# A change to a kernel

A Trainium2 kernel in raw Bass. Each change is traced through the code before it is run; then its result is given, and at the end why.

## The inputs

The reference program's inputs, by name, type and shape:

~~~text
x: float32 [4, 512, 512]
ctx_2048: float32 [4, 1601, 512]
g_xattn: float32 [1]
g_ffn: float32 [1]
L0_ffn_w_gate: float32 [512, 2048]
L0_ffn_w_up: float32 [512, 2048]
L0_ffn_w_down: float32 [2048, 512]
~~~

## The kernel

This version passes the check below. Parts that the changes do not touch are left out, as marked.

~~~python
from contextlib import ExitStack
import concourse.bass as bass
from concourse import mybir
F32 = mybir.dt.float32
F32R = mybir.dt.float32r
BF16 = mybir.dt.bfloat16
F16 = mybir.dt.float16
U32 = mybir.dt.uint32
ALU = mybir.AluOpType
ACT = mybir.ActivationFunctionType
AX = mybir.AxisListType
P = 128
HEADS = 16
HD = 32
EPS = 1e-5
MASKED = -1e30
S_BANKS = 2
M_BANKS = 3
P_RING = 8
def gated_cross_attention_ffn(nc, x, ctx_kv, g_xattn, g_ffn, w_gate, w_up, w_down, out):
    B, SQ, D = x.shape
    SK = ctx_kv.shape[1]
    INNER = w_gate.shape[1]
    QT = SQ // P
    HG = P // HD
    G = D // P
    UNITS = B * G
    KT = -(-SK // P)
    KLAST = SK - (KT - 1) * P
    SHIFT = SK - SQ
    SKP = SK + SK % 2
    SCALE = float(HD) ** -0.5
    VW = HD + 1
# ... lines 34 to 37 left out
    MASKW = P + 2
# ... lines 39 to 52 left out
    CHUNKS = [(t, a, w) for t in range(QT) for a, w in max_chunks(t)]
    NCH = len(CHUNKS)
    PER_T = [len(max_chunks(t)) for t in range(QT)]
    EXPS = 2 * KT
    GROUPS = -(-KT // 4)
    TG = GROUPS + 1
# ... lines 59 to 63 left out
    with ExitStack() as outer:
        def sem(name):
            return outer.enter_context(nc.semaphore(name))
        def keep(name, shape, dt=F32):
            return outer.enter_context(nc.sbuf_tensor(name, shape, dt))
        x_sb = keep("x_sb", [P, UNITS, QT, P])
# ... lines 70 to 122 stand in the diff
            if kind < 2:
                w = (w_gate, w_up)[kind].rearrange("(c p) n -> p c n", p=P)
                src = w[:, 2 * half:2 * half + 2, SQ * j:SQ * j + SQ]
            else:
                src = w_down[SQ * j:SQ * j + SQ, :].rearrange("(p m) d -> p m d", m=M)[:, 2 * half:2 * half + 2, :]
            sp.dma_start(dst, src).then_inc(w_loaded[q % 3], 16)
        with ExitStack() as ctx:
            def sb(name, shape, dt=F32):
                return ctx.enter_context(nc.sbuf_tensor(name, shape, dt))
            def pb(name, shape, dt=F32):
                return ctx.enter_context(nc.psum_tensor(name, shape, dt))
            kv_sb = sb("kv_sb", [P, 2, KT, P])
            v_ones = sb("v_ones", [P, 2, KT, HG, VW + 1])
            kT_hi = sb("kT_hi", [P, SKP], F32R)
            kT_lo = sb("kT_lo", [P, SKP], F32R)
            qT_hi = sb("qT_hi", [P, SQ], F32R)
            qT_lo = sb("qT_lo", [P, SQ], F32R)
            k_stack = sb("k_stack", [3 * HD + 1, 4 * 2, SKP], F32R)
            q_stack = sb("q_stack", [3 * HD + 1, 4 * 2, SQ], F32R)
            xq = sb("xq", [P, 2, QT, P])
            probs = sb("probs", [P, P_RING, SQ])
            oT = sb("oT", [64 + VW, 2, SQ])
            ident_b = sb("ident_b", [P, P], BF16)
            mask_k = sb("mask_k", [P, MASKW], BF16)
            mask_q = sb("mask_q", [P, P], BF16)
            mean_u = sb("mean_u", [P, UNITS, QT])
            rstd_u = sb("rstd_u", [P, UNITS, QT])
            max_part = sb("max_part", [P, 2, 2, NCH])
# ... lines 151 to 157 stand in the diff
            ps_max = [pb(f"ps_max{i}", [P, 512]) for i in range(M_BANKS)]
            ps_s = [pb(f"ps_s{i}", [P, 512]) for i in range(S_BANKS)]
            ps_o = pb("ps_o", [P, 512])
            ps_t = pb("ps_t", [P, 512])
            ps_m = pb("ps_m", [P, 512])
            consts_zero = sem("consts_zero")
# ... lines 164 to 167 left out
            unit_stats = sem("unit_stats")
            xq_ready = sem("xq_ready")
            t_ready = sem("t_ready")
            hi_ready = sem("hi_ready")
            lo_ready = sem("lo_ready")
            stack_loaded = [sem(f"stack_loaded{i}") for i in range(4)]
            scan_loaded = sem("scan_loaded")
            scan_read = sem("scan_read")
            amax_ready = sem("amax_ready")
# ... lines 177 to 179 left out
            max_read = sem("max_read")
# ... lines 181 to 183 left out
            s_ready = sem("s_ready")
            exp_done = sem("exp_done")
            pv_done = sem("pv_done")
# ... lines 187 to 192 left out
            def all_periods(eng, period):
                period(0, 0, True, 2)
                with eng.Fori(0, LOOPS) as it:
                    for c in range(1, 4):
                        period(it, c, True, 2)
# ... lines 198 to 207 stand in the diff
                return n * p + last + 1 + M_BANKS
# ... lines 209 to 214 left out
            def _(sp):
# ... lines 216 to 218 left out
                def load_kv(b, g, par):
# ... lines 220 to 223 left out
                    sp.dma_start(kv_sb[0:KLAST, par, KT - 1, :], src[(KT - 1) * P:SK, :]
                                 ).then_inc(kv_loaded[par], 16)
                def load_x(b):
                    for g in range(G):
# ... lines 228 to 234 stand in the diff
                        sp.dma_start(w_raw[:, i, :], src[n]).then_inc(scan_loaded, 16)
                def fill_stacks(v, par, r):
# ... lines 237 to 261 left out
                def period(it, c, more, left):
                    par, r = c // 2, c % 2
# ... lines 264 to 270 stand in the diff
                        if c == 1:
                            load_kv((it + 1) // 2, 2 * ((it + 1) % 2) + 1, 1)
                        else:
# ... lines 274 to 280 stand in the diff
            @block.gpsimd
# ... lines 282 to 293 stand in the diff
                                       base=0, pattern=[[-1, P]], channel_multiplier=1)
                pool.affine_select(out=mask_k[:, :], in_=mask_k[:, :], compare_op=ALU.is_gt, fill=MASKED,
# ... lines 296 to 301 stand in the diff
                        pool.wait_ge(pv_done, 2 * EXPS * (v - 1) + P_RING)
                    pool.sem_inc(pool_passed, 1)
                    pool.tensor_copy(v_ones[:, par, 0:KT - 1, :, 0:HD],
                                     kv_sb[:, par, 0:KT - 1, :].rearrange("p t (h d) -> p t h d", h=HG)
                                     ).then_inc(v_ready, 1)
# ... lines 307 to 312 stand in the diff
                    if c == 0 or (c == 2 and more):
                        copy_v(2 * it + par + 1, it + 1 + par, 1 - par)
# ... lines 315 to 318 left out
            @block.scalar
# ... lines 320 to 335 stand in the diff
                                   ACT.Copy).then_inc(row_copied, 1)
                def copy_o(p, c):
                    act.wait_ge(pv_done, EXPS * (p + 1) + P_RING)
                    act.wait_ge(ot_ready, p + 1)
# ... lines 340 to 364 stand in the diff
                                copy_o(p - 1, (c + 3) % 4)
# ... lines 366 to 376 left out
            def _(dve):
# ... lines 378 to 406 stand in the diff
                    dve.wait_ge(max_scored, 2 * NCH * p + i + 1)
                    dve.tensor_reduce(max_part[:, c % 2, hh, n:n + 1], ps_max[i % M_BANKS][:, 0:CHUNKS[n][2]],
                                      AX.X, ALU.max).then_inc(max_read, 1)
# ... lines 410 to 418 left out
                def add_attention(p, c, u):
# ... lines 420 to 423 left out
                    for hh in range(2):
                        last = dve.scalar_tensor_tensor(
                            att[:, :, hh, :], o[:, :, 64 * hh:64 * hh + HD], tanhs[:, 0:1],
                            den_inv[:, :, hh:hh + 1].to_broadcast([P, QT, HD]), ALU.mult, ALU.mult)
                    last.then_inc(tail_chain, 1)
                    dve.wait_ge(tail_chain, 2 * p + 2)
# ... lines 430 to 455 stand in the diff
                    dve.wait_ge(scale_chain, 1)
# ... lines 457 to 462 left out
                    dve.reciprocal(w_scale[:, :], inv_scale[:, :]).then_inc(scale_chain, 1)
# ... lines 464 to 476 stand in the diff
                        for chunk in chunks_at(p, c, kt, left):
                            read_max(*chunk)
                        if kt == 2:
                            prev = 2 * it - 1 if c == 0 else 2 * it + (c - 1) // 2
                            if not (isinstance(p, int) and p == 0):
# ... lines 482 to 489 stand in the diff
            def _(pe):
                pe.sem_inc(pv_done, P_RING)
                pe.sem_inc(ot_ready, 2)
# ... lines 493 to 509 stand in the diff
                    t, a, w = CHUNKS[n]
                    bank = ps_max[i % M_BANKS]
                    pe.wait_ge(max_read, max_reads_before(p, i))
# ... lines 513 to 519 left out
                def max_row(p, c, hh):
                    pe.wait_ge(neg_ready, 2 * (p + 1))
                    for t in range(QT):
# ... lines 523 to 537 stand in the diff
                    K, q0, e = key_rows(kt), q_start(kt), 2 * kt + hh
                    pe.wait_ge(exp_done, EXPS * p + e + 1 + S_BANKS)
# ... lines 540 to 546 left out
                def turn_o(p, c):
# ... lines 548 to 551 left out
                    last.then_inc(ot_ready, 1)
                for i in range(TG):
                    turn(0, 1, 0, i)
# ... lines 555 to 565 stand in the diff
                    first = isinstance(p, int) and p == 0
                    if left == 2:
                        if first:
                            pe.wait_ge(stack_loaded[1], 16 * STACK_DMAS)
                        else:
                            pe.wait_ge(stack_loaded[(c + 2) % 4], 16 * STACK_DMAS * (it + 1 + c // 2))
                    for kt in range(KT):
                        chunks = chunks_at(p, c, kt, left)
# ... lines 574 to 585 stand in the diff
                            turn_o(p - 1, (c + 3) % 4)
# ... lines 587 to 608 left out
        with ExitStack() as ctx:
            def sb(name, shape, dt=F32):
                return ctx.enter_context(nc.sbuf_tensor(name, shape, dt))
# ... lines 612 to 618 left out
            xn = sb("xn", [P, QT, G, P])
            xT_hi = sb("xT_hi", [P, G, SQ], F16)
            xT_lo = sb("xT_lo", [P, G, SQ], F16)
# ... lines 622 to 636 left out
            factors = sem("factors")
            xn_ready = sem("xn_ready")
            xt_turned = sem("xt_turned")
            xt_hi_ready = sem("xt_hi_ready")
            xt_lo_ready = sem("xt_lo_ready")
# ... lines 642 to 644 left out
            silu_ready = sem("silu_ready")
            hid_ready = sem("hid_ready")
# ... lines 647 to 654 left out
            y_ready = sem("y_ready")
# ... lines 656 to 662 stand in the diff
                return kind, *(w[:, j, 2 * half:2 * half + 2, :] for w in (wd_hi, wd_lo))
            def raw(q):
# ... lines 665 to 675 stand in the diff
                    load_piece(sp, q)
# ... lines 677 to 686 left out
            def _(act):
                def split(q):
# ... lines 689 to 703 stand in the diff
                        s = i % 2
                        act.wait_ge(gate_ready, n + 1)
                        if not (first and i < 2):
# ... lines 707 to 715 stand in the diff
                        act.activation(mag[:, i % M, :], hid[:, s, :], ACT.Abs).then_inc(mag_ready, 1)
                        act.activation(hid_hi[:, i % M, :], hid[:, s, :], ACT.Copy).then_inc(hid_hi_ready, 1)
# ... lines 718 to 739 stand in the diff
                    dve.scalar_tensor_tensor(lo, raw(q), w_scale[:, kind:kind + 1], hi, ALU.mult, ALU.subtract
                                             ).then_inc(w_rest, 1)
                def select(k):
                    dve.wait_ge(mag_ready, M * (k + 1))
                    dve.tensor_tensor(beats[:, 0:3, :], mag[:, 0:3, :], mag[:, 1:4, :], ALU.is_ge)
                    dve.tensor_tensor(beats[:, 3:5, :], mag[:, 0:2, :], mag[:, 2:4, :], ALU.is_ge)
                    dve.tensor_tensor(beats[:, 5, :], mag[:, 0, :], mag[:, 3, :], ALU.is_ge
                                      ).then_inc(beats_ready, 1)
                    dve.wait_ge(beats_ready, k + 1)
                    dve.tensor_tensor(wins[:, 0:2, :], beats[:, 0:2, :], beats[:, 3:5, :], ALU.add)
                    dve.tensor_tensor(wins[:, 2, :], beats[:, 2, :], beats[:, 3, :], ALU.subtract)
                    dve.tensor_tensor(wins[:, 3, :], beats[:, 2, :], beats[:, 4, :], ALU.add
                                      ).then_inc(wins_ready, 1)
                    dve.wait_ge(wins_ready, 3 * k + 1)
                    dve.tensor_tensor(wins[:, 1:3, :], wins[:, 1:3, :], beats[:, 0:2, :], ALU.subtract)
                    dve.tensor_tensor(wins[:, 0, :], wins[:, 0, :], beats[:, 5, :], ALU.add)
                    dve.tensor_tensor(wins[:, 3, :], wins[:, 3, :], beats[:, 5, :], ALU.add
                                      ).then_inc(wins_ready, 1)
                    dve.wait_ge(wins_ready, 3 * k + 2)
                    for m, (least, op) in enumerate(((1.5, ALU.is_gt), (0.5, ALU.is_gt), (-0.5, ALU.is_gt),
                                                     (1.5, ALU.is_lt))):
                        last = dve.tensor_scalar(wins[:, m, :], wins[:, m, :], least, None, op)
                    last.then_inc(wins_ready, 1)
                    dve.wait_ge(wins_ready, 3 * k + 3)
                    dve.wait_ge(hid_lo_ready, M * (k + 1))
                    if not (isinstance(k, int) and k == 0):
                        dve.wait_ge(kept_used, k)
# ... lines 767 to 788 stand in the diff
                        s = i % 2
                        dve.wait_ge(tanh_done, n + 1)
                        dve.scalar_tensor_tensor(silu[:, s, :], silu[:, s, :], 1.0, ps_g[s][:, :],
                                                 ALU.add, ALU.mult).then_inc(silu_ready, 1)
                        dve.wait_ge(silu_ready, n + 1)
                        dve.wait_ge(up_ready, n + 1)
                        if not (first and i < 2):
# ... lines 796 to 816 stand in the diff
                                  0.5 / (X_SCALE * X_SCALE * HID_SCALE), ALU.mult, ALU.mult).then_inc(factors, 1)
# ... lines 818 to 835 stand in the diff
                                last = pe.matmul(ps_d[t][:, :], a[:, m, rows], w[:, j, m, :],
                                                 start=(j == 0 and m == 0 and n == 0),
                                                 stop=(j == JB - 1 and m == M - 1 and n == 2))
                        if j == JB - 1:
                            last.then_inc(down_ready, 1)
                        elif t == QT - 1:
# ... lines 842 to 881 stand in the diff
def kernel(**inputs):
# ... lines 883 to 897 left out
~~~

## The check

Each version is built for the chip and then run in the instruction-level simulator with its race detector on. The run must end, and the outputs must be finite and agree with the reference within bounds. A version can fail by a data race, a semaphore race, a deadlock, NaN or inf, wrong values, a read of memory that it has not written, or a refusal by the build. The simulator fills memory that was never written with NaN and refuses most reads of bytes that still belong to an earlier tile.

## Change 1, to the kernel above

~~~diff
--- before.py
+++ after.py
@@ -70,53 +70,59 @@
         ident = keep("ident", [P, P])
         gates = keep("gates", [P, 2])
         tanhs = keep("tanhs", [P, 2])
-        stats = keep("stats", [P, B * QT, 6])
-        mv = keep("mv", [P, B * QT, 2])
-        var = keep("var", [P, B * QT])
-        root = keep("root", [P, B * QT])
-        rstd = keep("rstd", [P, B * QT])
-        tmp_s = keep("tmp_s", [P, B * QT])
+        stats = keep("stats", [P, QT, 6])
+        mv = keep("mv", [P, QT, 2])
+        var = keep("var", [P, QT])
+        root = keep("root", [P, QT])
+        tmp_s = keep("tmp_s", [P, QT])
+        mean = keep("mean", [P, B, QT])
+        rstd = keep("rstd", [P, B, QT])
         w_raw = keep("w_raw", [P, 3, SCAN])
         inv_scale = keep("inv_scale", [P, 3])
         w_scale = keep("w_scale", [P, 3])
         w_loaded = [sem(f"w_loaded{i}") for i in range(3)]
         ln_chain = sem("ln_chain")
-        root_ready = sem("root_ready")
+        rstd_ready = sem("rstd_ready")
         gates_loaded = sem("gates_loaded")
         tanh_ready = sem("tanh_ready")
         x_loaded = [sem("x_loaded_first"), sem("x_loaded_rest")]
         sp_passed = sem("sp_passed")
         pool_passed = sem("pool_passed")
-        def norm_stats(dve, turn, b0, b1):
-            done = [turn * 8]
-            n0, n1 = QT * b0, QT * b1
-            s = slice(n0, n1)
+        dve_passed = sem("dve_passed")
+        NORM_LINKS = 14
+        def norm_stats(dve, turn, b):
+            done = [NORM_LINKS * turn]
+            v, y, t = (w[:, :] for w in (var, root, tmp_s))
             def link(ins):
                 ins.then_inc(ln_chain, 1)
                 done[0] += 1
                 dve.wait_ge(ln_chain, done[0])
-            for n in range(n0, n1):
-                last = dve.bn_stats(stats[:, n, :], x_sb[:, G * (n // QT):G * (n // QT) + G, n % QT, :])
+            for n in range(QT):
+                xs = x_sb[:, :, n, :].rearrange("p (b g) d -> p b g d", b=B)[:, b]
+                last = dve.bn_stats(stats[:, n, :], xs)
             link(last)
-            for n in range(n0, n1):
+            dve.sem_inc(dve_passed, 1)
+            for n in range(QT):
                 last = dve.bn_aggr(mv[:, n, :], stats[:, n, :])
             link(last)
-            link(dve.tensor_scalar(var[:, s], mv[:, s, 1], EPS, None, ALU.add))
-            dve.wait_ge(root_ready, turn + 1)
-            link(dve.reciprocal(rstd[:, s], root[:, s]))
-            link(dve.tensor_tensor(tmp_s[:, s], rstd[:, s], rstd[:, s], ALU.mult))
-            link(dve.scalar_tensor_tensor(tmp_s[:, s], tmp_s[:, s], -0.5, var[:, s], ALU.mult, ALU.mult))
-            link(dve.scalar_tensor_tensor(root[:, s], tmp_s[:, s], 1.5, rstd[:, s], ALU.add, ALU.mult))
-            link(dve.tensor_copy(rstd[:, s], root[:, s]))
-        def norm_root(act, turn, b0, b1):
-            act.wait_ge(ln_chain, 8 * turn + 3)
-            act.activation(root[:, QT * b0:QT * b1], var[:, QT * b0:QT * b1], ACT.Sqrt).then_inc(root_ready, 1)
+            dve.tensor_copy(mean[:, b, :], mv[:, :, 0])
+            link(dve.tensor_scalar(v, mv[:, :, 1], EPS, None, ALU.add))
+            link(dve.reciprocal(t, v))
+            link(dve.tensor_scalar(t.bitcast(U32), t.bitcast(U32), 1, None, ALU.logical_shift_right))
+            link(dve.tensor_scalar(y, t, 0.97 * 2.0 ** 63.5, None, ALU.mult))
+            for step in range(3):
+                link(dve.tensor_tensor(t, y, y, ALU.mult))
+                link(dve.scalar_tensor_tensor(t, t, -0.5, v, ALU.mult, ALU.mult))
+                if step < 2:
+                    link(dve.scalar_tensor_tensor(y, t, 1.5, y, ALU.add, ALU.mult))
+            dve.scalar_tensor_tensor(rstd[:, b, :], t, 1.5, y, ALU.add, ALU.mult).then_inc(rstd_ready, 1)
         JB = INNER // SQ
         M = 4
         PIECES = 6 * JB
+        ORDER = [(0, 0), (0, 1), *((j - k // 2, k) for j in range(1, JB) for k in range(3)), (JB - 1, 2)]
         w_rest = sem("w_rest")
         def load_piece(sp, q):
-            j, kind, half = q // 6, q % 6 // 2, q % 2
+            j, kind, half = *ORDER[q // 2], q % 2
             if q >= 3:
                 sp.wait_ge(w_rest, q - 2)
             dst = w_raw[:, q % 3, :].rearrange("p (a n) -> p a n", a=2)
@@ -151,7 +157,7 @@
             neg_max = sb("neg_max", [P, 2, 2, QT], BF16)
             den_inv = sb("den_inv", [P, QT, 2])
             att = sb("att", [P, QT, 2, HD])
-            amax_part = sb("amax_part", [P, 3, 8])
+            amax_part = sb("amax_part", [P, 3, 8, 1])
             amax = sb("amax", [P, 3])
             amax_all = sb("amax_all", [P, 3])
             pow2 = sb("pow2", [P, 3])
@@ -198,10 +204,17 @@
                     period(it + 1, 0, True, 2)
                 for c in range(1, 4):
                     period(LOOPS, c, False, 3 - c)
+            CUTS = [0, 2, 4, 5, 8, 11, 14, 17, 19, 21, 23, 24, 25, 26]
             def chunks_at(p, c, kt, left):
                 if isinstance(p, int) and p == 0:
                     return [(1 + i // (2 * NCH), 1 + i // (2 * NCH), i % (2 * NCH)) for i in range(4 * kt, 4 * kt + 4)]
-                return [(p + 2, (c + 2) % 4, i) for i in (2 * kt, 2 * kt + 1)] if left == 2 else []
+                return [(p + 2, (c + 2) % 4, i) for i in range(CUTS[kt], CUTS[kt + 1])] if left == 2 else []
+            def score_bank(kt, hh, left):
+                return ps_s[hh] if left == 2 or (kt + left) % 2 == 1 else ps_max[hh]
+            START_BANKS = [ps_t, ps_m, ps_s[0], ps_s[1], ps_t]
+            START_CHUNKS = {14: 0, 17: 1, 20: 2, 22: 3, 24: 4}
+            def turn_bank(v, i):
+                return START_BANKS[i] if isinstance(v, int) and v < 2 else ps_t
             def max_reads_before(p, i):
                 n = 2 * NCH
                 last = i - M_BANKS if i >= M_BANKS else (n - 1 - (n - 1 - i) % M_BANKS) - n
@@ -228,7 +241,7 @@
                         sp.dma_start(x_sb[:, b * G + g, :, :], x_v[:, b, g]).then_inc(x_loaded[min(b, 1)], 16)
                 def scan_weights(n):
                     if not (isinstance(n, int) and n == 0):
-                        sp.wait_ge(scan_read, n)
+                        sp.wait_ge(scan_read, 3 * n)
                         sp.sem_inc(sp_passed, 1)
                     for i, w in enumerate((w_gate, w_up, w_down)):
                         src = w.rearrange("a n -> (a n)").rearrange("(p n k) -> n p k", p=P, k=SCAN)
@@ -264,7 +277,7 @@
                     u = 2 * it + par
                     if r == 0 and (more or c == 0):
                         fill_stacks(u + 1, 1 - par, 1)
-                    if c == 0:
+                    if c == 1:
                         scan_weights(it)
                     if r == 1 and more:
                         free_kv(u + 1)
@@ -274,7 +287,7 @@
                             load_kv(((it + 2) // 2) % B, 2 * ((it + 2) % 2), 0)
                         fill_stacks(u + 2, par, 0)
                 all_periods(sp, period)
-                sp.wait_ge(scan_read, 8)
+                sp.wait_ge(scan_read, 24)
                 for q in range(3):
                     load_piece(sp, q)
                 sp.wait_ge(kv_loaded[0], 32 * (UNITS // 2 + 1))
@@ -282,12 +295,10 @@
             def _(pool):
                 pool.memset(ident[:, :], 0.0)
                 pool.memset(ident_b[:, :], 0.0)
-                pool.memset(mask_k[:, :], 0.0)
-                pool.memset(mask_q[:, :], 0.0)
-                pool.memset(v_ones[:, :, :, :, :], 1.0)
                 pool.memset(kT_hi[:, SK:SKP].bitcast(F32), 0.0)
                 pool.memset(kT_lo[:, SK:SKP].bitcast(F32), 0.0)
-                pool.memset(oT[:, :, :], 0.0).then_inc(consts_zero, 1)
+                pool.memset(mask_k[:, :], 0.0)
+                pool.memset(mask_q[:, :], 0.0).then_inc(consts_zero, 1)
                 pool.wait_ge(consts_zero, 1)
                 for m in (ident, ident_b):
                     pool.affine_select(out=m[:, :], in_=m[:, :], compare_op=ALU.not_equal, fill=1.0,
@@ -296,6 +307,8 @@
                                    base=0, pattern=[[1, MASKW]], channel_multiplier=-1)
                 pool.affine_select(out=mask_q[:, :], in_=mask_q[:, :], compare_op=ALU.is_gt, fill=MASKED,
                                    base=0, pattern=[[-1, P]], channel_multiplier=1).then_inc(consts_ready, 1)
+                pool.memset(v_ones[:, :, :, :, :], 1.0)
+                pool.memset(oT[:, :, :], 0.0).then_inc(consts_zero, 1)
                 def copy_v(v, loads, par):
                     pool.wait_ge(kv_loaded[par], 32 * loads)
                     if not (isinstance(v, int) and v < 2):
@@ -307,6 +320,7 @@
                     pool.tensor_copy(v_ones[0:KLAST, par, KT - 1, :, 0:HD],
                                      kv_sb[0:KLAST, par, KT - 1, :].rearrange("p (h d) -> p h d", h=HG)
                                      ).then_inc(v_ready, 1)
+                pool.wait_ge(consts_zero, 2)
                 copy_v(0, 1, 0)
                 def period(it, c, more, left):
                     par = c // 2
@@ -320,16 +334,15 @@
             def _(act):
                 act.sem_inc(exp_done, S_BANKS)
                 act.sem_inc(o_copied, 1)
-                norm_root(act, 0, 0, 1)
                 act.wait_ge(gates_loaded, 32)
                 act.activation(tanhs[:, :], gates[:, :], ACT.Tanh).then_inc(tanh_ready, 1)
                 def round_hi(v, i):
                     act.wait_ge(t_ready, TG * v + i + 1)
                     if i < GROUPS:
                         w = min(512, SK - 512 * i)
-                        act.activation(kT_hi[:, 512 * i:512 * i + w], ps_t[:, 0:w], ACT.Copy).then_inc(hi_ready, 1)
+                        act.activation(kT_hi[:, 512 * i:512 * i + w], turn_bank(v, i)[:, 0:w], ACT.Copy).then_inc(hi_ready, 1)
                     else:
-                        act.activation(qT_hi[:, :], ps_t[:, :], ACT.Copy).then_inc(hi_ready, 1)
+                        act.activation(qT_hi[:, :], turn_bank(v, i)[:, :], ACT.Copy).then_inc(hi_ready, 1)
                 def copy_row(p, c, hh):
                     act.wait_ge(row_ready, 2 * p + hh + 1)
                     act.activation(q_stack[3 * HD:3 * HD + 1, 2 * c + hh, :], ps_m[3 * HD:3 * HD + 1, :],
@@ -340,25 +353,22 @@
                     act.activation(oT[:, c % 2, :], ps_o[0:64 + VW, :], ACT.Copy).then_inc(o_copied, 1)
                 for i in range(TG):
                     round_hi(0, i)
-                for hh in range(2):
-                    copy_row(0, 0, hh)
                 for i in (0, 1):
                     act.wait_ge(stack_loaded[i], 16 * STACK_DMAS)
                 for i in range(TG):
                     round_hi(1, i)
-                norm_root(act, 1, 1, B)
+                for hh in range(2):
+                    copy_row(0, 0, hh)
                 def period(it, c, more, left):
                     p = 4 * it + c
                     u = 2 * it + c // 2
-                    if c == 2 and not more:
-                        norm_root(act, 2, 0, B - 1)
                     for kt in range(KT):
                         K, w = key_rows(kt), SQ - q_start(kt)
                         for hh in range(2):
                             e = 2 * kt + hh
                             act.wait_ge(s_ready, EXPS * p + e + 1)
                             act.wait_ge(pv_done, EXPS * p + e + 1)
-                            act.activation(probs[0:K, (EXPS * c + e) % P_RING, 0:w], ps_s[hh][0:K, 0:w],
+                            act.activation(probs[0:K, (EXPS * c + e) % P_RING, 0:w], score_bank(kt, hh, left)[0:K, 0:w],
                                            ACT.Exp, scale=SCALE).then_inc(exp_done, 1)
                         if kt == 0:
                             if not (isinstance(p, int) and p == 0):
@@ -378,29 +388,27 @@
                 dve.sem_inc(max_read, M_BANKS)
                 dve.memset(ps_o[:, :], 0.0)
                 dve.memset(k_stack[3 * HD:3 * HD + 1, :, :].bitcast(F32), 1.0).then_inc(ones_row, 1)
-                def unit_norms(turn, b0, b1):
-                    for dst, src in ((mean_u, mv[:, :, 0]), (rstd_u, rstd[:, :])):
+                def unit_norms(turn, b):
+                    dve.wait_ge(rstd_ready, turn + 1)
+                    for dst, src in ((mean_u, mean), (rstd_u, rstd)):
                         dve.tensor_copy(
-                            dst[:, :, :].rearrange("p (b g) t -> p b g t", b=B)[:, b0:b1],
-                            src.rearrange("p (b t) -> p b t", b=B)[:, b0:b1].unsqueeze(2).to_broadcast(
-                                [P, b1 - b0, G, QT])).then_inc(unit_stats, 1)
-                    dve.wait_ge(unit_stats, 2 * (turn + 1))
-                dve.wait_ge(x_loaded[0], 16 * G)
-                norm_stats(dve, 0, 0, 1)
-                unit_norms(0, 0, 1)
-                def norm_q(u, par):
-                    for t in range(QT):
-                        last = dve.tensor_scalar(xq[:, par, t, :], x_sb[:, u, t, :], mean_u[:, u, t:t + 1],
-                                                 rstd_u[:, u, t:t + 1], ALU.subtract, ALU.mult)
-                    last.then_inc(xq_ready, 1)
+                            dst[:, :, :].rearrange("p (b g) t -> p b g t", b=B)[:, b],
+                            src[:, b, :].unsqueeze(1).to_broadcast([P, G, QT])
+                            ).then_inc(unit_stats, 1)
+                def norm_q(v, par, tiles):
+                    for t in tiles:
+                        last = dve.tensor_scalar(xq[:, par, t, :], x_sb[:, v, t, :], mean_u[:, v, t:t + 1],
+                                                 rstd_u[:, v, t:t + 1], ALU.subtract, ALU.mult)
+                    if QT - 1 in tiles:
+                        last.then_inc(xq_ready, 1)
                 def rest_lo(v, i):
                     dve.wait_ge(hi_ready, TG * v + i + 1)
                     if i < GROUPS:
                         s = slice(512 * i, min(SK, 512 * i + 512))
-                        dve.tensor_tensor(kT_lo[:, s], ps_t[:, 0:s.stop - s.start], kT_hi[:, s].bitcast(F32),
+                        dve.tensor_tensor(kT_lo[:, s], turn_bank(v, i)[:, 0:s.stop - s.start], kT_hi[:, s].bitcast(F32),
                                           ALU.subtract).then_inc(lo_ready, 1)
                     else:
-                        dve.tensor_tensor(qT_lo[:, :], ps_t[:, :], qT_hi[:, :].bitcast(F32),
+                        dve.tensor_tensor(qT_lo[:, :], turn_bank(v, i)[:, :], qT_hi[:, :].bitcast(F32),
                                           ALU.subtract).then_inc(lo_ready, 1)
                 def read_max(p, c, i):
                     hh, n = i // NCH, i % NCH
@@ -430,26 +438,30 @@
                     xs = x_sb[:, u, :, 64 * (c % 2):64 * (c % 2) + 64]
                     dve.tensor_tensor(xs, xs, att[:, :, :, :].rearrange("p t h d -> p t (h d)"),
                                       ALU.add).then_inc(x_added, 1)
-                norm_q(0, 0)
-                for i in range(TG):
+                for i in range(GROUPS):
                     rest_lo(0, i)
+                dve.wait_ge(x_loaded[0], 16 * G)
+                norm_stats(dve, 0, 0)
+                unit_norms(0, 0)
+                dve.wait_ge(unit_stats, 2)
+                norm_q(0, 0, range(QT))
+                rest_lo(0, GROUPS)
                 for i in range(2 * NCH):
                     read_max(0, 0, i)
+                    if i < QT:
+                        norm_q(1, 1, (i,))
+                    if i in START_CHUNKS:
+                        rest_lo(1, START_CHUNKS[i])
                 join_max(0, 0)
-                norm_q(1, 1)
-                for i in range(TG):
-                    rest_lo(1, i)
-                dve.wait_ge(x_loaded[1], 16 * G * (B - 1))
-                norm_stats(dve, 1, 1, B)
-                unit_norms(1, 1, B)
                 dve.wait_ge(tanh_ready, 1)
-                def read_scan(n):
+                NORM_STEPS = [4, 6, 7, 9]
+                def read_scan(n, i):
                     dve.wait_ge(scan_loaded, 48 * (n + 1))
-                    dve.tensor_reduce(amax_part[:, :, n], w_raw[:, :, :], AX.X, ALU.max,
+                    dve.tensor_reduce(amax_part[:, i, n, :], w_raw[:, i, :], AX.X, ALU.max,
                                       apply_absolute_value=True).then_inc(scan_read, 1)
                 def join_scans():
-                    dve.wait_ge(scan_read, 8)
-                    dve.tensor_reduce(amax[:, :], amax_part[:, :, :], AX.X, ALU.max).then_inc(amax_ready, 1)
+                    dve.wait_ge(scan_read, 24)
+                    dve.tensor_reduce(amax[:, :], amax_part[:, :, :, 0], AX.X, ALU.max).then_inc(amax_ready, 1)
                 def weight_scales():
                     dve.wait_ge(amax_shared, 1)
                     dve.tensor_scalar(amax[:, :], amax_all[:, :], 1e-30, None, ALU.max).then_inc(scale_chain, 1)
@@ -464,13 +476,11 @@
                 def period(it, c, more, left):
                     p = 4 * it + c
                     u = 2 * it + c // 2
-                    if c % 2 == 1 and more:
-                        norm_q(u + 2, c // 2)
-                    if c == 1 and not more:
+                    if c == 2 and not more:
                         join_scans()
-                    if c == 2 and not more:
+                    if c == 3 and not more:
                         weight_scales()
-                        norm_stats(dve, 2, 0, B - 1)
+                        norm_stats(dve, LOOPS + 1, B - 2)
                     for kt in range(KT):
                         if left and kt == join_step(p):
                             join_max(p + 1, (c + 1) % 4)
@@ -482,8 +492,16 @@
                                 add_attention(p - 1, (c + 3) % 4, prev)
                         if more and kt in TURN_STEPS[c % 2]:
                             rest_lo(u + 2, TURN_STEPS[c % 2][kt])
-                        if c == 0 and kt == 8:
-                            read_scan(it)
+                        if c % 2 == 0 and more and kt in NORM_STEPS:
+                            if kt == NORM_STEPS[0]:
+                                dve.wait_ge(unit_stats, 2 * ((it + 1) // 2 + 1) if not isinstance(it, int) else 2)
+                            norm_q((u + 2) % UNITS, c // 2, (NORM_STEPS.index(kt),))
+                        if c == 1 and kt in (6, 8, 10):
+                            read_scan(it, (6, 8, 10).index(kt))
+                        if c == 3 and more and kt == 8:
+                            dve.wait_ge(x_loaded[1], 16 * G * (B - 1))
+                            norm_stats(dve, it + 1, (it + 1) % B)
+                            unit_norms(it + 1, (it + 1) % B)
                 all_periods(dve, period)
                 add_attention(4 * LOOPS + 3, 3, 2 * LOOPS + 1)
             @block.tensor
@@ -493,17 +511,21 @@
                 pe.wait_ge(consts_ready, 1)
                 pe.wait_ge(ones_row, 1)
                 def turn(v, loads, par, i):
-                    pe.wait_ge(lo_ready, TG * v + i)
+                    bank = turn_bank(v, i)
+                    if not (isinstance(v, int) and v < 2):
+                        pe.wait_ge(lo_ready, TG * v + i)
+                    elif i == TG - 1 or v == 1:
+                        pe.wait_ge(lo_ready, TG * v + 1 if i == TG - 1 else TG)
                     if i < GROUPS:
                         pe.wait_ge(kv_loaded[par], 32 * loads)
                         for t in range(4 * i, min(KT, 4 * i + 4)):
                             K = key_rows(t)
-                            last = pe.transpose(ps_t[:, P * (t % 4):P * (t % 4) + K], kv_sb[0:K, par, t, :],
+                            last = pe.transpose(bank[:, P * (t % 4):P * (t % 4) + K], kv_sb[0:K, par, t, :],
                                                 ident[0:K, 0:K])
                     else:
                         pe.wait_ge(xq_ready, v + 1)
                         for t in range(QT):
-                            last = pe.transpose(ps_t[:, P * t:P * t + P], xq[:, par, t, :], ident[:, :])
+                            last = pe.transpose(bank[:, P * t:P * t + P], xq[:, par, t, :], ident[:, :])
                     last.then_inc(t_ready, 1)
                 def score_max(p, c, i):
                     hh, n = i // NCH, i % NCH
@@ -523,15 +545,22 @@
                         last = pe.matmul(ps_m[3 * HD:3 * HD + 1, P * t:P * t + P], neg_max[:, c % 2, hh, t:t + 1],
                                          ident_b[:, :], start=True, stop=True)
                     last.then_inc(row_ready, 1)
-                def score(p, c, kt, hh):
+                def score(p, c, kt, hh, left):
                     K, q0, slot = key_rows(kt), q_start(kt), 2 * c + hh
-                    pe.wait_ge(exp_done, EXPS * p + 2 * kt + hh + 1)
+                    bank = score_bank(kt, hh, left)
+                    e = 2 * kt + hh
+                    if left == 2 or (left == 1 and e < 4):
+                        pe.wait_ge(exp_done, EXPS * p + e + 1)
+                        if left == 1 and e == 2:
+                            pe.wait_ge(max_read, 8 * NCH * (LOOPS + 1) + M_BANKS)
+                    else:
+                        pe.wait_ge(exp_done, EXPS * p + e - 1)
                     d = diagonal(kt)
-                    last = pe.matmul(ps_s[hh][0:K, 0:SQ - q0], k_stack[:, slot, P * kt:P * kt + K],
+                    last = pe.matmul(bank[0:K, 0:SQ - q0], k_stack[:, slot, P * kt:P * kt + K],
                                      q_stack[:, slot, q0:SQ], start=True, stop=True)
                     if d:
                         m0, w = d
-                        last = pe.matmul(ps_s[hh][0:K, 0:w], ident_b[0:K, 0:K], mask_k[0:K, m0:m0 + w],
+                        last = pe.matmul(bank[0:K, 0:w], ident_b[0:K, 0:K], mask_k[0:K, m0:m0 + w],
                                          start=False, stop=True, skip_group_check=True)
                     last.then_inc(s_ready, 1)
                 def values(p, c, kt, hh, unit=None):
@@ -555,11 +584,12 @@
                 pe.wait_ge(stack_loaded[0], 16 * STACK_DMAS)
                 for i in range(2 * NCH):
                     score_max(0, 0, i)
+                    if i in START_CHUNKS:
+                        turn(1, 1, 1, START_CHUNKS[i])
+                pe.wait_ge(lo_ready, 2 * TG)
                 max_row(0, 0, 0)
                 pe.wait_ge(row_copied, 1)
                 max_row(0, 0, 1)
-                for i in range(TG):
-                    turn(1, 1, 1, i)
                 def period(it, c, more, left):
                     p = 4 * it + c
                     u = 2 * it + c // 2
@@ -574,12 +604,12 @@
                         half = len(chunks) // 2
                         if kt == 0:
                             pe.wait_ge(row_copied, 2 * (p + 1))
-                        score(p, c, kt, 0)
+                        score(p, c, kt, 0, left)
                         for chunk in chunks[:half]:
                             if first and chunk[0] == 2 and chunk[2] == 0:
                                 pe.wait_ge(stack_loaded[2], 16 * STACK_DMAS)
                             score_max(*chunk)
-                        score(p, c, kt, 1)
+                        score(p, c, kt, 1, left)
                         if more and kt in TURN_STEPS[c % 2]:
                             turn(u + 2, it + 2, c // 2, TURN_STEPS[c % 2][kt])
                         if kt == 2 and not first:
@@ -656,7 +686,7 @@
             y_stored = sem("y_stored")
             block = ctx.enter_context(nc.Block())
             def weights_of(q):
-                j, kind, half = q // 6, q % 6 // 2, q % 2
+                j, kind, half = *ORDER[q // 2], q % 2
                 if kind < 2:
                     hi, lo = ((wg_hi, wg_lo), (wu_hi, wu_lo))[kind]
                     return kind, *(w[:, 2 * half:2 * half + 2, SQ * j:SQ * j + SQ] for w in (hi, lo))
@@ -665,11 +695,16 @@
                 return w_raw[:, q % 3, :].rearrange("p (a n) -> p a n", a=2)
             def pieces_after(i):
                 j, m = i // M, i % M
-                return range(6 * (j + 1) + 2 * m, 6 * (j + 1) + 2 * m + 2) if m < 3 and j + 1 < JB else ()
+                q = 4 + 6 * j + 2 * (m - 1)
+                return range(q, q + 2) if m < 3 and 4 <= q < PIECES else ()
             def all_batches(eng, batch):
-                batch(0, True)
-                with eng.Fori(1, B) as b:
-                    batch(b, False)
+                batch(0)
+                with eng.Fori(1, B - 1) as b:
+                    batch(b)
+                batch(B - 1)
+            def is_batch(b, n):
+                return isinstance(b, int) and b == n
+            XT_BANKS = [ps_g[0], ps_u[0], ps_g[1], ps_u[1]]
             @block.sync
             def _(sp):
                 for q in range(3, PIECES):
@@ -689,15 +724,21 @@
                     kind, hi, _lo = weights_of(q)
                     act.wait_ge(w_loaded[q % 3], 16 * (q // 3 + 1))
                     act.activation(hi, raw(q), ACT.Copy, scale=w_scale[:, kind:kind + 1]).then_inc(w_round, 1)
-                def batch(b, first):
+                def turned_hi(b):
                     for c in range(G):
                         act.wait_ge(xt_turned, G * b + c + 1)
-                        if c == 0 and not first:
+                        if c == 0 and not is_batch(b, 0):
                             act.wait_ge(up_ready, IT * b)
-                        act.activation(xT_hi[:, c, :], ps_g[c % 2][:, :], ACT.Copy, scale=X_SCALE
+                        act.activation(xT_hi[:, c, :], XT_BANKS[c][:, :], ACT.Copy, scale=X_SCALE
                                        ).then_inc(xt_hi_ready, 1)
+                def batch(b):
+                    first = is_batch(b, 0)
                     if first:
-                        split(3)
+                        for q in (0, 1):
+                            split(q)
+                        turned_hi(0)
+                        for q in (2, 3):
+                            split(q)
                         act.wait_ge(factors, 2)
                     for i in range(IT):
                         n = IT * b + i
@@ -707,9 +748,6 @@
                             act.wait_ge(hid_ready, n - 1)
                         act.activation(silu[:, s, :], ps_g[s][:, :], ACT.Tanh, scale=tanh_scale[:, 0:1]
                                        ).then_inc(tanh_done, 1)
-                        if first and i == 0:
-                            for q in (4, 5):
-                                split(q)
                         act.wait_ge(hid_ready, n + 1)
                         if i % M == 0 and not (first and i == 0):
                             act.wait_ge(kept_ready, JB * b + i // M)
@@ -718,22 +756,23 @@
                         if first:
                             for q in pieces_after(i):
                                 split(q)
-                for q in range(3):
-                    split(q)
-                norm_root(act, 3, B - 1, B)
+                    if not is_batch(b, B - 1):
+                        turned_hi(b + 1)
                 all_batches(act, batch)
             @block.vector
             def _(dve):
-                def norm_tokens(b):
-                    if not isinstance(b, int):
+                def norm_tokens(b, tiles):
+                    if 0 in tiles and not is_batch(b, 0):
                         dve.wait_ge(xt_turned, G * b)
-                    for t in range(QT):
-                        last = dve.tensor_scalar(xn[:, t, :, :],
-                                                 x_sb[:, :, t, :].rearrange("p (b g) d -> p b g d", b=B)[:, b],
-                                                 mv[:, :, 0].rearrange("p (b t) -> p b t", b=B)[:, b, t:t + 1],
-                                                 rstd[:, :].rearrange("p (b t) -> p b t", b=B)[:, b, t:t + 1],
-                                                 ALU.subtract, ALU.mult)
-                    last.then_inc(xn_ready, 1)
+                    for t in tiles:
+                        dve.tensor_scalar(xn[:, t, :, :],
+                                          x_sb[:, :, t, :].rearrange("p (b g) d -> p b g d", b=B)[:, b],
+                                          mean[:, b, t:t + 1], rstd[:, b, t:t + 1], ALU.subtract, ALU.mult).then_inc(xn_ready, 1)
+                def turned_lo(b):
+                    for c in range(G):
+                        dve.wait_ge(xt_hi_ready, G * b + c + 1)
+                        dve.scalar_tensor_tensor(xT_lo[:, c, :], XT_BANKS[c][:, :], X_SCALE, xT_hi[:, c, :],
+                                                 ALU.mult, ALU.subtract).then_inc(xt_lo_ready, 1)
                 def split(q):
                     kind, hi, lo = weights_of(q)
                     dve.wait_ge(w_round, q + 1)
@@ -767,22 +806,20 @@
                     dve.tensor_tensor(kept_hi[:, :, :], hid_hi[:, :, :], wins[:, :, :], ALU.mult)
                     dve.tensor_tensor(kept_lo[:, :, :], hid_lo[:, :, :], wins[:, :, :], ALU.mult
                                       ).then_inc(kept_ready, 1)
-                def add_down(b):
-                    for t in range(QT):
+                def add_down(b, tiles):
+                    for t in tiles:
                         dve.wait_ge(down_ready, QT * b + t + 1)
                         xv = x_sb[:, :, t, :].rearrange("p (b g) d -> p b g d", b=B)[:, b]
                         dve.scalar_tensor_tensor(xv, ps_d[t][:, :].rearrange("p (g d) -> p g d", g=G),
                                                  out_scale[:, 0:1], xv, ALU.mult, ALU.add).then_inc(y_ready, 1)
-                def batch(b, first):
-                    if not first:
-                        norm_tokens(b)
-                        select(JB * b - 1)
-                    for c in range(G):
-                        dve.wait_ge(xt_hi_ready, G * b + c + 1)
-                        dve.scalar_tensor_tensor(xT_lo[:, c, :], ps_g[c % 2][:, :], X_SCALE, xT_hi[:, c, :],
-                                                 ALU.mult, ALU.subtract).then_inc(xt_lo_ready, 1)
+                def batch(b):
+                    first = is_batch(b, 0)
                     if first:
-                        for q in range(4):
+                        norm_tokens(0, range(QT))
+                        for q in (0, 1):
+                            split(q)
+                        turned_lo(0)
+                        for q in (2, 3):
                             split(q)
                     for i in range(IT):
                         n = IT * b + i
@@ -796,21 +833,25 @@
                             dve.wait_ge(hid_lo_ready, n - 1)
                         dve.scalar_tensor_tensor(hid[:, s, :], silu[:, s, :], HID_SCALE, ps_u[s][:, :],
                                                  ALU.mult, ALU.mult).then_inc(hid_ready, 1)
-                        if first and i == 0:
-                            for q in (4, 5):
-                                split(q)
                         dve.wait_ge(hid_hi_ready, n + 1)
                         dve.tensor_tensor(hid_lo[:, i % M, :], hid[:, s, :], hid_hi[:, i % M, :],
                                           ALU.subtract).then_inc(hid_lo_ready, 1)
                         if first:
                             for q in pieces_after(i):
                                 split(q)
-                        if i % M == M - 1 and i < IT - 1:
+                        if first and i == STATS_TILE:
+                            norm_stats(dve, LOOPS + 2, B - 1)
+                        if not first and i in ADD_TILES:
+                            add_down(b - 1, ADD_TILES[i])
+                        if not is_batch(b, B - 1) and i in NORM_TILES:
+                            norm_tokens(b + 1, NORM_TILES[i])
+                        if i == IT - 1 and not is_batch(b, B - 1):
+                            turned_lo(b + 1)
+                        if i % M == M - 1:
                             select(JB * b + i // M)
-                        if i == M and not first:
-                            add_down(b - 1)
-                norm_tokens(0)
-                norm_stats(dve, 3, B - 1, B)
+                STATS_TILE = 10
+                ADD_TILES = {2: (0, 1), 4: (2,), 5: (3,)}
+                NORM_TILES = {12: (0, 1), 13: (2, 3)}
                 dve.tensor_scalar(tanh_scale[:, :], inv_scale[:, 0:1], 0.5 / X_SCALE, None, ALU.mult
                                   ).then_inc(factors, 1)
                 dve.tensor_scalar(out_scale[:, :], inv_scale[:, 0:1], inv_scale[:, 1:2],
@@ -818,18 +859,19 @@
                 dve.wait_ge(factors, 2)
                 dve.tensor_scalar(out_scale[:, :], out_scale[:, :], inv_scale[:, 2:3], tanhs[:, 1:2],
                                   ALU.mult, ALU.mult).then_inc(factors, 1)
+                dve.wait_ge(factors, 3)
                 all_batches(dve, batch)
-                select(JB * B - 1)
-                dve.wait_ge(factors, 3)
-                add_down(B - 1)
+                add_down(B - 1, range(QT))
             @block.tensor
             def _(pe):
-                def down(b, j):
+                def down(b, j, behind=None):
                     k = JB * b + j
                     pe.wait_ge(kept_ready, k + 1)
-                    if j == 0 and not (isinstance(b, int) and b == 0):
+                    if j == 0 and not is_batch(b, 0):
                         pe.wait_ge(y_ready, QT * b)
                     for t in range(QT):
+                        if t == 2 and behind:
+                            behind()
                         rows = slice(P * t, P * t + P)
                         for m in range(M):
                             for n, (a, w) in enumerate(((kept_hi, wd_hi), (kept_hi, wd_lo), (kept_lo, wd_hi))):
@@ -842,40 +884,45 @@
                             last.then_inc(kept_used, 1)
                     if j == JB - 1:
                         pe.sem_inc(kept_used, 1)
-                def batch(b, first):
-                    pe.wait_ge(xn_ready, b + 1)
+                def turn_x(b):
+                    pe.wait_ge(xn_ready, QT * (b + 1))
                     for c in range(G):
-                        if c < 2:
-                            if not first:
-                                pe.wait_ge(silu_ready, IT * b)
-                        else:
-                            pe.wait_ge(xt_lo_ready, G * b + c - 1)
+                        if not is_batch(b, 0):
+                            pe.wait_ge(hid_ready if c % 2 else silu_ready, IT * b - 1 + c // 2)
                         for t in range(QT):
-                            last = pe.transpose(ps_g[c % 2][:, P * t:P * t + P], xn[:, t, c, :], ident[:, :])
+                            last = pe.transpose(XT_BANKS[c][:, P * t:P * t + P], xn[:, t, c, :], ident[:, :])
                         last.then_inc(xt_turned, 1)
-                    if not first:
-                        down(b - 1, JB - 1)
+                def batch(b):
+                    first = is_batch(b, 0)
+                    if first:
+                        turn_x(0)
                     pe.wait_ge(xt_lo_ready, G * (b + 1))
                     for i in range(IT):
                         j, m = i // M, i % M
                         n = IT * b + i
                         s = i % 2
                         if first and m == 0:
-                            pe.wait_ge(w_rest, 6 * j + 4)
+                            pe.wait_ge(w_rest, 6 * j + 2 - (2 if j else 0))
                         for w_hi, w_lo, bank, read, ready in ((wg_hi, wg_lo, ps_g[s], silu_ready, gate_ready),
                                                               (wu_hi, wu_lo, ps_u[s], hid_ready, up_ready)):
                             if not (first and i < 2):
                                 pe.wait_ge(read, n - 1)
+                            if first and m == 0 and bank is ps_u[0]:
+                                pe.wait_ge(w_rest, 6 * j + 4 - (2 if j else 0))
                             cols = slice(SQ * j + m, SQ * j + SQ, M)
                             for c in range(G):
                                 for k, (w, xx) in enumerate(((w_hi, xT_hi), (w_hi, xT_lo), (w_lo, xT_hi))):
                                     last = pe.matmul(bank[:, :], w[:, c, cols], xx[:, c, :],
                                                      start=c == 0 and k == 0, stop=c == G - 1 and k == 2)
                             last.then_inc(ready, 1)
+                        if i == 1 and not first:
+                            pe.wait_ge(w_rest, PIECES)
+                            down(b - 1, JB - 1)
                         if m == M - 1 and j > 0:
                             if first:
-                                pe.wait_ge(w_rest, 6 * j)
-                            down(b, j - 1)
+                                pe.wait_ge(w_rest, 6 * j + 4)
+                            last_block = j == JB - 1 and not is_batch(b, B - 1)
+                            down(b, j - 1, (lambda: turn_x(b + 1)) if last_block else None)
                 all_batches(pe, batch)
                 down(B - 1, JB - 1)
 _INS = ["x", "ctx_2048", "g_xattn", "g_ffn", "L0_ffn_w_gate", "L0_ffn_w_up", "L0_ffn_w_down"]
~~~

### Trace

1. Hunks in order.
 - Norm: `stats`, `mv`, `var` shrink; new `mean`, `rstd` per batch; ScalarE Sqrt replaced by a bit shift and Newton steps on VectorE; `rstd_ready`, `dve_passed`, `NORM_LINKS`; piece `ORDER`.
 - `amax_part` gets a dim; `CUTS`, `score_bank`, `turn_bank`, `START_CHUNKS`.
 - Sync: `scan_read` counts by 3, scans at c == 1.
 - Pool: `v_ones`, `oT` memsets moved behind the masks.
 - Scalar: `norm_root` removed, `copy_row` later, `score_bank`.
 - Vector: interleaved start, `norm_q` at `NORM_STEPS`, stats at c == 3.
 - Tensor: `turn`, `score` waits, start loop.
 - FFN: piece waits, `XT_BANKS`, `turn_x` inside `down`, select/add/norm tiles, last batch peeled.

2. Sizes. `CUTS` has 14 entries ending at 26, so KT = 13, NCH = 13, EXPS = 26, GROUPS = 4, TG = 5. Eight scans give LOOPS = 7, UNITS = 16, G = 4, B = 4; M = 4 and tiles to 13 fit JB = 4, IT = 16, PIECES = 24.

3. Does `ln_chain` agree with 14? Links: stats 1, aggr 2, var 3, reciprocal 4, shift 5, scale 6, then 3 + 3 + 2 = 14. Turns used: 0; 1 to 7 at c == 3 with more; 8 = LOOPS + 1; 9 = LOOPS + 2. Contiguous, each starting at 14·turn.
 Arithmetic: 1/v = 2^e shifted right is near 2^(e/2 − 63.5), and 2^63.5 restores it; 0.97 centres the error, and three Newton steps suffice. The Trainium skill says raw-bit mode makes logical shifts exact. `rstd` has no link, but `rstd_ready` is waited in `unit_norms`; the FFN reads come blocks or many waits later.

4. Whose statistics survive? Loop turn it+1 uses batch (it+1) % 4: 1, 2, 3, 0, 1, 2, 3. Turns 4 and 5 (it = 3, 4) see batches 0 and 1 complete. Turns 6 and 7 catch batches 2 and 3 partly updated, but turns 8 and 9 recompute them. Does turn 7 spoil `mean_u` for units 12 to 15? Unit 15 is normalised at it = 6, c = 2, kt 9, before c = 3. First need of batch 1 is v = 4 at it = 1, c = 0; turn 1 ran at it = 0, c = 3, and the wait is 2·((1+1)//2+1) = 4. At it = 7 the wait is 10, met at turn 4; v = 16 % 16 = 0 is in bounds and writes a spare xq. Turn 6 reads x that `add_attention` wrote at kt 2; between, `read_max` waits `max_scored`, for which PE waited `max_read` increments that follow the add. Ordered.

5. Is xq overwritten early? Unit v−2's transposes fed `t_ready`, `hi_ready` and `rest_lo` on this same engine long before. For v ≥ 1 the normalisation moved earlier, so `xq_ready` v+1 cannot come later than it did.

6. Scan: for n, SP waits 3n, loads three slices, DVE waits 48(n+1) and reads i = 0, 1, 2 at kt 6, 8, 10. After n = 7 the count is 24, matching `join_scans` at c == 2 and SP's last wait. `amax_part[:, i, n, :]` is written for all 24 before the join.

7. Start banks. turn(0, 0..3) fill ps_t, ps_m, ps_s[0], ps_s[1]; turn(0,4) waits `lo_ready` 1, ps_t's read. turn(1, 0..3) wait 5; turn(1,4) waits 6. ps_m and ps_s are reused after `lo_ready` 10. Can the start stick? At i = 24 PE needs xq_ready 2 (DVE i = 3) and lo_ready 6 (DVE i = 14); ACT runs round_hi(1) after the stack loads and copy_row afterwards. The SP start lines that fill stacks 0 and 1 are left out; the old order also needed them before the periods. No cycle in the printed lines.

8. Pool: consts_zero 1 covers ident and masks; 2 covers `v_ones` and `oT`, waited before `copy_v(0,...)`. The first ACT `oT` write waits `pv_done`; the PV matmuls that raise it consume `v_ones`, copied behind that wait, and the copy covers all 97 rows.

9. `score_bank`. left = 1: even kt on ps_s, odd on ps_max; left = 0 the reverse, so kt 12 (ps_s) is followed by kt 0 (ps_max). With the initial 2, waiting 26p+e−1 means exp e−4 done, the prior user of that bank. For left = 1, e = 0, 1 wait for e−2; e = 2 also waits max_read 8·13·8+3 = 835: 32 periods × 26 = 832 reads plus 3, all issued by p = 29. ACT uses the same function. Closed.

10. Chunks: `CUTS` changes only the pace, at most three per kt, and the scored period p+2 is joined later, so `join_max(p+1)` still finds its parity full.

11. Pieces. `ORDER`: (0,0),(0,1),(1,0),(1,1),(0,2),(2,0),(2,1),(1,2),(3,0),(3,1),(2,2),(3,2): 12 pairs. `pieces_after`: i = 1 gives 4,5; 2: 6,7; 4: 8,9; ... 13: 22,23; all 24 once. Gate waits by j: 2, 6, 12, 18; gate pairs end at 2, 6, 12, 18. Up: 4, 8, 14, 20, also right. Down j−1: 10, 16, 22 for pairs 4, 7, 10; the final 24 is waited at batch 1, i = 1. Each is split on earlier tiles, so no wait is circular.

12. `turn_x(b+1)` runs in `down(b, 2)` at i = 15. For b+1 = 1: ps_g[0] waits silu_ready 15 (tile 14), ps_u[0] hid_ready 15, ps_g[1] silu_ready 16, ps_u[1] hid_ready 16. Right readers each. `xn_ready` 8 comes from tiles 12, 13. `xT_hi` is rewritten after up_ready 16, `xT_lo` behind it. The next batch waits `xt_lo_ready` 8 before touching those banks.

13. Cycle at the batch end? DVE turned_lo needs ACT turned_hi, which needs turn_x, which needs down(b,2), gated by select at i = 11. Then select(3) waits kept_used 3 from the same down finishing. PE waits on neither at that time. Closes.

14. `pe.sem_inc(kept_used, 1)` after the last down: can it precede the matmuls? The Trainium skill says a sequencer increment is no completion signal. The next select is at i = 3, after DVE waited `up_ready` of tile 3, whose matmul follows down (at i = 1); matmuls complete in order. Thus `kept` is free.

15. add_down at i = 2, 4, 5 precedes down(b,0) at i = 7, waiting y_ready 4b. Batch 3 is the integer B−1, so it skips the turn; its final down and add follow. Stats for batch 3 at i = 10 of batch 0 precede norm_tokens(3) in batch 2.

16. Weighing: no fault found. The riskiest new access is the matmul into `ps_max`, closed by the 835 wait and the e−4 rule; next is `turn_x` into live tile banks, closed by IT·b−1+c//2. A pass is forecast, with the left-out SP start and TURN_STEPS as residual doubt.

Verdict before the run: it passes the check (chance of passing: 82 in 100).

### Result

The version passed the check.

## Why change 1 passed

A near version failed with a data race:

~~~text
PsumBankConflict: PSUM bank conflict (core 0): Activation READ(ps_s0) and the earlier PE WRITE(ps_s0) both use PSUM bank 3, partitions 0-31, and nothing orders them: the earlier instruction is PE instruction #3669 and engine Activation is only synchronized with PE instructions through #3664.
Prior Instruction I-4784 :  PE Matmult wait:S[exp_done]>=805 out=[dt.float32@ps_s0_set:[[512, 128], [1, 512]]] in=[dt.float32r@q_stack_set+3072:[[4096, 97], [1, 512]], dt.float32r@k_stack_set+9612:[[12816, 97], [1, 128]]] start_tensor_calc=True stop_tensor_calc=True tile_size=(128, 128) tile_position=(0, 0)  update:S[s_ready]++1
[cut]
~~~

From that version to this one:

~~~diff
--- before.py
+++ after.py
@@ -211,5 +211,5 @@
                 return [(p + 2, (c + 2) % 4, i) for i in range(CUTS[kt], CUTS[kt + 1])] if left == 2 else []
             def score_bank(kt, hh, left):
-                return ps_s[hh] if left == 2 or kt % 2 == 0 else ps_max[hh]
+                return ps_s[hh] if left == 2 or (kt + left) % 2 == 1 else ps_max[hh]
             START_BANKS = [ps_t, ps_m, ps_s[0], ps_s[1], ps_t]
             START_CHUNKS = {14: 0, 17: 1, 20: 2, 22: 3, 24: 4}
~~~

The riskiest place is the last two periods, where `score` runs four exps ahead: `pe.wait_ge(exp_done, EXPS * p + e - 1)`. `exp_done` starts at 2 and `EXPS` is 26, so for global exp E = 26p + e this proves only that exps up to E − 4 have finished. The previous reader of the bank must therefore be four exps back.

`(kt + left) % 2 == 1` keeps that true across the period edge. With `left` 1, kt 12 uses `ps_s`; with `left` 0, kt 0 uses `ps_max`, last read at kt 11, four exps earlier.

The near version used `kt % 2 == 0` in both periods, so kt 12 and the next kt 0 shared `ps_s`. Its message shows this: `S[exp_done]>=805` is 26·31 + 0 − 1, so the write is exp 806's score into `ps_s[0]`. Only exps through 802 are proved done, and exp 804 reads that bank (the reader's number is cut, so 804 is likely).

The rule, from the message and the Trainium skill's PSUM page: two engines on one bank and quadrant need an order between them.

On entry to `left` 1, `ps_s` is reused two exps back, but `e < 4` waits for `EXPS * p + e + 1`. `ps_max` waits for `max_read` 835, which is 832 + 3.

The trace in hindsight. The forecast was right. Step 9 decided it: "kt 12 (ps_s) is followed by kt 0 (ps_max)", with the wait proving exp e−4 done. That is exactly the edge where the near version broke. Step 2 inferred `LOOPS` 7 from eight scans, since its definition is left out; the near message's 805 fits p = 31, the last of 32 periods. The doubt over the left-out start loads and `TURN_STEPS` is settled for the simulator by the pass; a chip was not run.

To carry over. When a bank-rotation rule depends on the period and the wait looks a fixed number of readers back, count the distance across each period edge, last step to first step, as well as within a period.
